# A change to a kernel

A Trainium2 kernel in Tile for eight cores. Each change is traced through the code before it is run; then its result is given, and at the end why.

## The inputs

From the reference program:

~~~python
kernel_name = 'mk_adj_preln_d1_adj_r2_c4dc38'
_drawn_inputs = setup_float32
def setup_float32(seed: int=0):
    np.random.seed(seed)
    _w = jnp.asarray
    def _rec_inputs():
        import jax
        import jax.numpy as jnp
        _gk = jax.random.key(0)
        x = 7.22e-05 + 1 * jax.random.normal(jax.random.fold_in(_gk, 1), (64, 128, 128), jnp.float32)
        _w = (1.0 + jnp.arange(128, dtype=jnp.float32)) ** (-0.5)
        _w = _w / _w.mean()
        _pij = jnp.clip(0.0625 * _w[:, None] * _w[None, :], 0.0, 1.0)
        _a = jax.random.uniform(jax.random.fold_in(_gk, 2), (64, 128, 128)) < _pij
        _af = _a.astype(jnp.float32)
        adj = _af
        _nm = jnp.ones((64, 128), dtype=bool)
        nodemask = jnp.where(_nm, 1.0, 0.0).astype(jnp.float32)
        return (x, adj, nodemask)
    x, adj, nodemask = _rec_inputs()
    def _L0_gnn_setup():
        import jax, jax.numpy as jnp
        import numpy as np
        B, N, D, C, L = (64, 256, 128, 128, 5)
        EDGE_P = 0.02
        def _gru_cell(m, h, w_ih, w_hh, b_ih, b_hh):
            gi = m @ w_ih.T + b_ih
            gh = h @ w_hh.T + b_hh
            i_r, i_z, i_n = jnp.split(gi, 3, axis=-1)
            h_r, h_z, h_n = jnp.split(gh, 3, axis=-1)
            r = jax.nn.sigmoid(i_r + h_r)
            z = jax.nn.sigmoid(i_z + h_z)
            n = jnp.tanh(i_n + r * h_n)
            return (1.0 - z) * n + z * h
        key = jax.random.key(0)
        ks = jax.random.split(key, 8)
        x = jax.random.normal(ks[0], (B, N, D), dtype=jnp.float32)
        adj = (jax.random.uniform(ks[1], (B, N, N)) < EDGE_P).astype(jnp.float32)
        mask = jnp.ones((B, N), dtype=jnp.float32)
        s = 1.0 / np.sqrt(C).astype(np.float32)
        weight = jax.random.uniform(ks[2], (L, C, C), minval=-s, maxval=s, dtype=jnp.float32)
        w_ih = jax.random.uniform(ks[3], (3 * C, C), minval=-s, maxval=s, dtype=jnp.float32)
        w_hh = jax.random.uniform(ks[4], (3 * C, C), minval=-s, maxval=s, dtype=jnp.float32)
        b_ih = jax.random.uniform(ks[5], (3 * C,), minval=-s, maxval=s, dtype=jnp.float32)
        b_hh = jax.random.uniform(ks[6], (3 * C,), minval=-s, maxval=s, dtype=jnp.float32)
        return dict(x=x, adj=adj, mask=mask, weight=weight, w_ih=w_ih, w_hh=w_hh, b_ih=b_ih, b_hh=b_hh)
    _L0_gnn_all = _L0_gnn_setup()
    _L0_gnn_in = {k: v for k, v in _L0_gnn_all.items() if k in ('weight', 'w_ih', 'w_hh', 'b_ih', 'b_hh')}
    del _L0_gnn_all
    return {'x': x, 'adj': adj, 'nodemask': nodemask, 'L0_gnn_weight': _L0_gnn_in['weight'], 'L0_gnn_w_ih': _L0_gnn_in['w_ih'], 'L0_gnn_w_hh': _L0_gnn_in['w_hh'], 'L0_gnn_b_ih': _L0_gnn_in['b_ih'], 'L0_gnn_b_hh': _L0_gnn_in['b_hh']}
def setup_float32(seed=0):
    import zlib
    import numpy as np
    out = dict(_drawn_inputs(seed))
    spreads = {}
    factors = {}
    for name, (base, spread) in spreads.items():
        noise = np.random.default_rng([zlib.crc32(name.encode()), seed]).standard_normal(out[name].shape)
        drawn = base * np.exp(spread * noise) if base else spread * noise
        out[name] = jnp.asarray(drawn.astype(out[name].dtype))
    for name, factor in factors.items():
        out[name] = (out[name] * factor).astype(out[name].dtype)
    return out
def setup_inputs():
    return {k: jnp.asarray(v).astype(jnp.bfloat16) for k, v in setup_float32(0).items()}
~~~

## The kernel

This version passes the check below.

~~~python
import concourse.tile as tile
from concourse import mybir, masks
from concourse.libnrt import ArmIdentity
from concourse.kernels.custom_comms.operand import get_peer_info
ACT = mybir.ActivationFunctionType
ALU = mybir.AluOpType
BF = mybir.dt.bfloat16
F32 = mybir.dt.float32
ENG = mybir.EngineType
SH = ("core_a", "core_b", "hbm")
def input_shard_spec():
    return {"x": (SH, None, None), "adj": (SH, None, None), "nodemask": (SH, None)}
def chip_pas(arm):
    base = arm.logical - arm.logical % 8
    by_logical = {ArmIdentity(k, n=128).logical: ArmIdentity(k, n=128).pa for k in range(128)}
    return [by_logical[base + r] for r in range(8)]
ORDER = """
bs0:D ve0:D bs2:D pow0:P dm:PE dm:PE dm:PE dm:PE dm:PE dm:PE dm:PE dm:PE dm:PE dm:PE whT:PE ap00:D ve2:P
ap01:D dm:PE dm:PE dm:PE dm:PE dm:PE dm:PE dm:PE tr0:PE whC:A pow2:P bs1:D ve1:P ev0:A wiT:PE a010:D pow1:P
ap20:D sm:PE dm:PE m00:PE ap21:D tr2:PE bs3:D ap11:D za00:PE ap10:D wiC:A a012:P mc00:A ra00:PE ag00:PE smc:A
ev2:A m02:PE tr1:PE hn00:PE ac00:A gz00:PE mc02:A a011:D ev1:D gr00:PE sz00:A ag02:PE ve3:P pow3:P sr00:A
m01:PE gi00:PE a013:P ap30:D mc01:A hn02:PE ac02:D ra02:PE ap31:D gr02:PE u00:P za02:PE sr02:A t00:D tr3:PE
gz02:PE ag01:PE na00:PE sz02:A n00:A gi02:PE ev3:D ra01:PE ac01:D t02:D m03:PE za01:PE gr01:PE v00:D mc03:A
gz01:PE hn01:PE sr01:A w00:P h00:D sz01:A ag03:PE na02:PE u02:P gi01:PE ac03:D ra03:PE m10:PE n02:A gr03:PE
za03:PE t01:D gz03:PE na01:PE w02:P mc10:A sr03:A ag10:PE hn03:PE sz03:A u01:P n01:A gi03:PE v02:D h02:D
za10:PE m12:PE ac10:D t03:D mc12:A gz10:PE v01:D w01:P ra10:PE gr10:PE ag12:PE na03:PE h01:D ac12:D hn10:PE
sz10:A gi10:PE m11:PE za12:PE sr10:A gz12:PE w03:P ra12:PE n03:A gr12:PE u03:P u10:P mc11:A t10:D sz12:A v03:D
hn12:PE ag11:PE h03:D ac11:D na10:PE gi12:PE w10:P sr12:A za11:PE t12:D w12:P m13:PE n10:A ra11:PE gz11:PE
hn11:PE u12:P v10:D gr11:PE mc13:A sz11:A sr11:A h10:D ag13:PE na12:PE gi11:PE ra13:PE ac13:D n12:A m20:PE
mc20:A za13:PE gr13:PE t11:D v12:D gz13:PE hn13:PE sr13:A w11:P ag20:PE na11:PE sz13:A gi13:PE n11:A h12:D
ac20:D u11:P ra20:PE m22:PE t13:D gr20:PE za20:PE mc22:A v11:D gz20:PE ag22:PE h11:D u13:P na13:PE w13:P
hn20:PE gi20:PE sr20:A sz20:A n13:A m21:PE ac22:D ra22:PE t20:D gr22:PE za22:PE mc21:A v13:D gz22:PE hn22:PE
ag21:PE sr22:A na20:PE h13:D ac21:D gi22:PE sz22:A m23:PE n20:A mc23:A u20:P t22:D v20:D za21:PE gz21:PE w20:P
ra21:PE w22:P gr21:PE ag23:PE sz21:A h20:D na22:PE sr21:A hn21:PE ac23:D n22:A gi21:PE u22:P m30:PE za23:PE
gz23:PE ra23:PE t21:D mc30:A gr23:PE v22:D ag30:PE h22:D sz23:A na21:PE hn23:PE gi23:PE w21:P sr23:A ac30:D
u21:P m32:PE ra30:PE gr30:PE t23:D n21:A za30:PE u23:P hn30:PE mc32:A sr30:A v21:D gz30:PE sz30:A gi30:PE
na23:PE ag32:PE ra32:PE n23:A h21:D m31:PE t30:D mc31:A w23:P u30:P za32:PE na30:PE ac32:D v23:D hn32:PE
gr32:PE n30:A h23:D ag31:PE gz32:PE gi32:PE hn31:PE ac31:D m33:PE sr32:A ra31:PE sz32:A gr31:PE w30:P za31:PE
v30:D t32:D h30:D mc33:A w32:P gz31:PE ag33:PE sr31:A sz31:A ac33:D na32:PE gi31:PE t31:D m40:PE n32:A mc40:A
za33:PE gz33:PE u32:P ra33:PE gr33:PE v32:D sz33:A hn33:PE ag40:PE h32:D sr33:A ac40:D na31:PE gi33:PE u31:P
m42:PE za40:PE t33:D n31:A gz40:PE ra40:PE gr40:PE hn40:PE v31:D mc42:A ag42:PE na33:PE w31:P sz40:A gi40:PE
h31:D sr40:A ac42:D za42:PE m41:PE ra42:PE t40:D n33:A gz42:PE gr42:PE mc41:A u33:P hn42:PE sz42:A w33:P
gi42:PE sr42:A ag41:PE na40:PE y40:P v33:D u40:D h33:D ac41:D ra41:PE m43:PE za41:PE gr41:PE w40:P t42:D
gz41:PE y42:P n40:A mc43:A hn41:PE v40:D sr41:A gi41:PE u42:P px0:PE na42:PE sz41:A n42:A w42:D h40:D ag43:PE
po0:PE ra43:PE za43:PE t41:D na41:PE px2:PE o0:A ac43:D y41:P hn43:PE snd0:P v42:D h42:D gr43:PE gz43:PE n41:A
gi43:PE w41:P sr43:A po2:PE u41:D o2:A v41:D t43:D h41:D sz43:A px1:PE na43:PE po1:PE n43:A y43:D snd2:P o1:A
w43:P u43:D v43:D h43:D px3a:PE px3b:PE po3b:PE snd1:P po3a:PE o3a:D o3b:A snd3:P
"""
def kernel(tc, ins, outs):
    nc = tc.nc
    with (
        tc.sbuf_pool(name="const", bufs=1) as cp,
        tc.sbuf_pool(name="work", bufs=4) as wp,
        tc.psum_pool(name="ps", bufs=2) as pp,
    ):
        ident = cp.tile([128, 128], BF, name="ident")
        masks.make_identity(nc, ident[:])
        ev = [cp.tile([128, 7, 256], BF, name=f"ev{g}") for g in range(4)]
        with tc.collective(replica_groups=[list(range(8))], shared_outs=[e[:] for e in ev], sems=4) as cc:
            body(tc, nc, cc, cp, wp, pp, ev, ident, ins, outs[0])
def body(tc, nc, cc, cp, wp, pp, ev, ident, ins, out):
    x, adj, mask = ins["x"], ins["adj"], ins["nodemask"]
    W, wih, whh = ins["L0_gnn_weight"], ins["L0_gnn_w_ih"], ins["L0_gnn_w_hh"]
    bih, bhh = ins["L0_gnn_b_ih"], ins["L0_gnn_b_hh"]
    B, L, NG, GB = 8, 5, 4, 2
    SPLIT = True
    C = GB * 128
    xr = cp.tile([128, NG, GB, 128], BF, name="xr")
    at = cp.tile([128, B, 128], BF, name="at")
    a01 = cp.tile([128, B, 128], BF, name="a01")
    wt = cp.tile([128, L, 128], BF, name="wt")
    wi = cp.tile([128, 3, 128], BF, name="wi")
    wh = cp.tile([128, 3, 128], BF, name="wh")
    wiT = cp.tile([128, 384], BF, name="wiT")
    whT = cp.tile([128, 384], BF, name="whT")
    sm = cp.tile([2, 384], BF, name="sm")
    ones = cp.tile([2, 1], BF, name="ones")
    smT = cp.tile([128, 4], F32, name="smT")
    warm = cp.tile([128, 1], F32, name="warm")
    wz = cp.tile([128, 512], BF, name="wz")
    mkb = cp.tile([128, B * 128], BF, name="mkb")
    stats = cp.tile([128, NG, GB, 6], F32, name="stats")
    mv = cp.tile([128, NG, GB, 2], F32, name="mv")
    rstd = cp.tile([128, NG, GB], F32, name="rstd")
    ve = cp.tile([128, NG, GB], F32, name="ve")
    nmr = cp.tile([128, NG, GB], F32, name="nmr")
    nhalf = cp.tile([128, B], F32, name="nhalf")
    h0 = cp.tile([128, NG, GB, 128], BF, name="h0")
    ot = [cp.tile([128, GB, 128], BF, name=f"ot{g}") for g in range(NG)]
    b_in, b_hn = smT[:, 2:3], smT[:, 3:4]
    xv = x.rearrange("(n b) j c -> n (b j) c", n=NG).rearrange("n (p s) c -> p n s c", s=GB)
    nc.vector.memset(wz[:], 0.0)
    nc.vector.memset(ones[:], 1.0)
    nc.sync.dma_start(out=xr[:, 0], in_=xv[:, 0])
    nc.scalar.dma_start(out=wh[:], in_=whh.rearrange("(p s) c -> p s c", s=3))
    nc.sync.dma_start(out=xr[:, 1:4], in_=xv[:, 1:4])
    nc.scalar.activation(warm[:], wz[:, 0:1], ACT.Sigmoid)
    nc.scalar.dma_start(out=wt[:, 0, :], in_=W[0])
    nc.sync.dma_start(out=sm[0:1, :], in_=bih.rearrange("(o p) -> o p", o=1))
    nc.scalar.dma_start(out=wi[:], in_=wih.rearrange("(p s) c -> p s c", s=3))
    nc.sync.dma_start(out=sm[1:2, :], in_=bhh.rearrange("(o p) -> o p", o=1))
    for b in range(0, B, GB):
        nc.sync.dma_start(out=at[:, b : b + GB, :], in_=adj[b : b + GB].rearrange("b i j -> i b j"))
    nc.sync.dma_start(out=wt[:, 1:3, :], in_=W[1:3].rearrange("l d e -> d l e"))
    nc.sync.dma_start(out=wt[:, 3:5, :], in_=W[3:5].rearrange("l d e -> d l e"))
    nc.sync.dma_start(out=mkb[:], in_=mask[:, :].flatten().partition_broadcast(128))
    V = {"D": nc.vector, "P": nc.gpsimd}
    E = {}
    def acopy(e, dst, src):
        if e == "A":
            nc.scalar.copy(dst, src)
        else:
            nc.vector.tensor_copy(dst, src)
    nc.gpsimd.memset(nhalf[:], -0.5)
    dmb = []
    def e_dm(e):
        if not dmb:
            dmb.append(pp.tile([128, C], F32, name="pw", tag="rz", bufs=2))
        nc.tensor.matmul(dmb[0][:], wz[:, 0:128], wz[:, 0:C], start=True, stop=True)
    E["dm"] = e_dm
    def ma(n, dt):
        return pp.tile([128, n], dt, name="ma", tag="ma", bufs=4)[:]
    def mm(out, lhs, rhs, start, stop):
        nc.tensor.matmul(out, lhs, rhs, start=start, stop=stop)
    def split(v, s):
        return v.rearrange("p (s c) -> p s c", s=s)
    def weights(nm, src, dst):
        box = {}
        def e_t(e):
            box["pt"] = split(ma(384, BF), 3)
            for s in range(3):
                nc.tensor.transpose(box["pt"][:, s, :], src[:, s, :], ident[:])
        def e_c(e):
            acopy(e, dst[:].rearrange("c (p s) -> c p s", s=3), box["pt"].rearrange("c s p -> c p s"))
        E[nm + "T"], E[nm + "C"] = e_t, e_c
    weights("wh", wh, whT)
    weights("wi", wi, wiT)
    bx0 = {}
    def e_sm(e):
        p = bx0["p"] = ma(4, F32)
        mm(p[:, 0:1], sm[:, 0:128], ones[:, 0:1], True, False)
        mm(p[:, 1:2], sm[:, 128:256], ones[:, 0:1], False, False)
        mm(p[:, 2:3], sm[0:1, 256:384], ones[0:1, 0:1], False, False)
        mm(p[:, 3:4], sm[:, 256:384], ident[0:2, 1:2], False, True)
    def e_smc(e):
        acopy(e, smT[:], bx0["p"])
    E["sm"], E["smc"] = e_sm, e_smc
    hs = {}
    def newh(g):
        hs[g] = wp.tile([128, C], BF, name=f"h{g}", tag=f"h{g}", bufs=3)
        return hs[g]
    def startup(g):
        def e_bs(e):
            for s in range(GB):
                nc.vector.bn_stats(stats[:, g, s, :], xr[:, g, s, :])
            for s in range(GB):
                nc.vector.bn_aggr(mv[:, g, s, :], stats[:, g, s, :])
        E[f"bs{g}"] = e_bs
        E[f"ve{g}"] = lambda e: V[e].tensor_scalar(ve[:, g, :], mv[:, g, :, 1], 1e-5, None, op0=ALU.add)
        def e_nm(e):
            if e == "D":
                nc.vector.scalar_tensor_tensor(nmr[:, g, :], mv[:, g, :, 0], -1.0, rstd[:, g, :], op0=ALU.mult, op1=ALU.mult)
            else:
                nc.gpsimd.tensor_scalar(nmr[:, g, :], mv[:, g, :, 0], -1.0, None, op0=ALU.mult)
                nc.gpsimd.tensor_mul(nmr[:, g, :], nmr[:, g, :], rstd[:, g, :])
        E[f"nm{g}"] = e_nm
        E[f"pow{g}"] = lambda e: nc.gpsimd.tensor_tensor(rstd[:, g, :], ve[:, g, :], nhalf[:, 0:GB], op=ALU.pow)
        def e_ap(e, s):
            if e == "A":
                nc.scalar.activation(h0[:, g, s, :], xr[:, g, s, :], ACT.Relu, bias=nmr[:, g, s : s + 1], scale=rstd[:, g, s : s + 1])
            else:
                nc.vector.tensor_scalar(h0[:, g, s, :], xr[:, g, s, :], mv[:, g, s, 0:1], rstd[:, g, s : s + 1],
                                        op0=ALU.subtract, op1=ALU.mult)
        for s in range(GB):
            E[f"ap{g}{s}"] = lambda e, s=s: e_ap(e, s)
        box = {}
        def e_tr(e):
            box["pt"] = split(ma(C, BF), GB)
            for s in range(GB):
                nc.tensor.transpose(box["pt"][:, s, :], h0[:, g, s, :], ident[:])
        def e_ev(e):
            src = box["pt"].rearrange("c s p -> c p s")
            dst = newh(g)[:].rearrange("c (p s) -> c p s", s=GB)
            if e == "A":
                nc.scalar.activation(dst, src, ACT.Relu)
            else:
                nc.vector.tensor_scalar(dst, src, 0.0, None, op0=ALU.max)
        E[f"tr{g}"], E[f"ev{g}"] = e_tr, e_ev
        gs = slice(g * GB, (g + 1) * GB)
        def e_a01(e):
            if e == "D":
                nc.vector.tensor_scalar(a01[:, gs, :], at[:, gs, :], 0.0, None, op0=ALU.not_equal)
            else:
                nc.gpsimd.tensor_scalar(a01[:, gs, :], at[:, gs, :], 0.0, 0.0, op0=ALU.is_equal, op1=ALU.is_equal)
        E[f"a01{g}"] = e_a01
    def layer(l, g):
        bx = {}
        k = f"{l}{g}"
        def T(nm):
            bx[nm] = wp.tile([128, C], BF, name=nm, bufs=6)
            return bx[nm][:]
        def e_m(e):
            bx["h"] = hs[g]
            bx["pm"] = ma(C, F32)
            for b in range(GB):
                nc.tensor.matmul(bx["pm"][:, b * 128 : (b + 1) * 128], bx["h"][:, b * 128 : (b + 1) * 128],
                                 wt[:, l, :], start=True, stop=True)
        def e_ag(e):
            bx["pa"] = ma(C, F32)
            for b in range(GB):
                nc.tensor.matmul(bx["pa"][:, b * 128 : (b + 1) * 128], bx["m"][:, b * 128 : (b + 1) * 128],
                                 a01[:, g * GB + b, :], start=True, stop=True)
        def e_ra(e):
            bx["pr"] = pp.tile([128, C], F32, name="pr", tag="rz", bufs=2)
            mm(bx["pr"][:], whT[:, 0:128], hs[g][:], True, False)
        def e_za(e):
            bx["pz"] = pp.tile([128, C], F32, name="pz", tag="rz", bufs=2)
            mm(bx["pz"][:], whT[:, 128:256], hs[g][:], True, False)
        def e_hn(e):
            bx["hi"] = pp.tile([128, 2, C], F32, name="phi", tag="hi", bufs=2)
            mm(bx["hi"][:, 0, :], whT[:, 256:384], hs[g][:], True, True)
        E["m" + k], E["ag" + k], E["ra" + k], E["za" + k], E["hn" + k] = e_m, e_ag, e_ra, e_za, e_hn
        E["mc" + k] = lambda e: acopy(e, T("m"), bx["pm"])
        E["ac" + k] = lambda e: acopy(e, T("a"), bx["pa"])
        E["gr" + k] = lambda e: mm(bx["pr"][:], wiT[:, 0:128], bx["a"][:], False, True)
        E["gz" + k] = lambda e: mm(bx["pz"][:], wiT[:, 128:256], bx["a"][:], False, True)
        E["gi" + k] = lambda e: mm(bx["hi"][:, 1, :], wiT[:, 256:384], bx["a"][:], True, False)
        E["sr" + k] = lambda e: nc.scalar.activation(T("r"), bx["pr"][:], ACT.Sigmoid, bias=smT[:, 0:1])
        E["sz" + k] = lambda e: nc.scalar.activation(T("z"), bx["pz"][:], ACT.Sigmoid, bias=smT[:, 1:2])
        E["t" + k] = lambda e: nc.vector.scalar_tensor_tensor(
            T("t"), bx["hi"][:, 0, :], b_hn, bx["r"][:], op0=ALU.add, op1=ALU.mult)
        E["na" + k] = lambda e: mm(bx["hi"][:, 1, :], ident[:], bx["t"][:], False, True)
        gm = slice(g * C, (g + 1) * C)
        E["y" + k] = lambda e: V[e].tensor_mul(T("z2"), bx["z"][:], mkb[:, gm])
        if l == L - 1:
            E["u" + k] = lambda e: V[e].tensor_sub(T("u"), mkb[:, gm], bx["z2"][:])
        else:
            E["u" + k] = lambda e: V[e].tensor_scalar(T("u"), bx["z"][:], -1.0, 1.0, op0=ALU.mult, op1=ALU.add)
        E["w" + k] = lambda e: V[e].tensor_mul(T("w"), bx["z2" if l == L - 1 else "z"][:], hs[g][:])
        E["n" + k] = lambda e: nc.scalar.activation(T("n"), bx["hi"][:, 1, :], ACT.Tanh, bias=b_in)
        E["v" + k] = lambda e: V[e].tensor_mul(T("v"), bx["u"][:], bx["n"][:])
        E["h" + k] = lambda e: V[e].tensor_add(newh(g)[:], bx["v"][:], bx["w"][:])
    def own(g):
        return ot[g][:].rearrange("p s c -> p (s c)")
    def dst(g):
        return out.rearrange("(r n b) j c -> n r (b j c)", r=8, n=NG)[g].rearrange("r (p f) -> p r f", p=128)
    seq = [int(w[3]) for w in ORDER.split() if w.startswith("snd")]
    def send(g):
        for arm in tc.SwitchCoreId([ENG.Pool], n=128):
            pas = chip_pas(arm)
            me = arm.logical % 8
            if me != 0:
                peer = get_peer_info(pas[me], pas[0])
                cc.remote_dma(ev[g][:, me - 1, :], own(g), remote_sem=cc.sems[g], pid=peer.peer_pid,
                              routing_id=peer.peer_routing_id, dma_engine_mask=peer.peer_dma_mask)
            elif g == seq[0]:
                cc.wait_entry_barrier(synchronizes=[t[:] for t in ev])
    def receive():
        for arm in tc.SwitchCoreId([ENG.Pool, ENG.SP], n=128):
            pas = chip_pas(arm)
            if arm.logical % 8 != 0:
                continue
            total = sum(get_peer_info(pas[r], pas[0]).peer_dma_mask.bit_count() for r in range(1, 8))
            def mine(g):
                nc.sync.dma_start(out=dst(g)[:, 0, :], in_=own(g))
            mine(seq[0])
            for n, g in enumerate(seq):
                if n + 1 < NG:
                    mine(seq[n + 1])
                cc.wait_inc(cc.sems[g], total, acquire=[ev[g][:]])
                nc.sync.dma_start(out=dst(g)[:, 1:8, :], in_=ev[g][:])
    def finish(g):
        bx = {}
        last = SPLIT and g == NG - 1
        def e_px(e, b):
            if last:
                bx[b] = ma(128, F32)
                mm(bx[b], ident[:], xr[:, g, b], True, False)
            else:
                bx[b] = split(ma(C, F32), GB)
                mm(bx[b], ident[:], xr[:, g], True, False)
        def e_po(e, b):
            hv = hs[g][:].rearrange("c (p s) -> c s p", s=GB)
            if last:
                mm(bx[b], hv[:, b, :], ident[:], False, True)
            else:
                for s in range(GB):
                    mm(bx[b][:, s, :], hv[:, s, :], ident[:], False, s == GB - 1)
        def e_o(e, b):
            acopy(e, ot[g][:, b] if last else ot[g][:], bx[b])
        for b, sb in enumerate(("a", "b") if last else ("",)):
            E[f"px{g}{sb}"] = lambda e, b=b: e_px(e, b)
            E[f"po{g}{sb}"] = lambda e, b=b: e_po(e, b)
            E[f"o{g}{sb}"] = lambda e, b=b: e_o(e, b)
        E[f"snd{g}"] = lambda e: send(g)
    for g in range(NG):
        startup(g)
        finish(g)
        for l in range(L):
            layer(l, g)
    with tc.manual_schedule(engines={ENG.PE, ENG.Activation, ENG.DVE, ENG.Pool}):
        for item in ORDER.split():
            name, e = item.split(":")
            E[name](e)
        receive()
~~~

## The check

Each version is built for the chip and then run in the instruction-level simulator with its race detector on. The run must end, and the outputs must be finite and agree with the reference within bounds. A version can fail by a data race, a semaphore race, a deadlock, NaN or inf, wrong values, a read of memory that it has not written, or a refusal by the build. The simulator fills memory that was never written with NaN and refuses most reads of bytes that still belong to an earlier tile. Tile gives a tile its slot at its first write; tiles of one tag take their slots in the order in which the code first writes them, while other ready work may be reordered; a deadlock over slots is found when the kernel is built. The race detector takes semaphore waits and drains, with what follows from them, as order. Queue order serves between TensorE's matmuls and transposes, except in the row-tile case below; on another engine it does not order a compute instruction's write after an earlier compute instruction's read, whatever the distance. It also counts as data races, when nothing orders them, two engines on one PSUM bank and 32-partition quadrant, reads included; two matmuls from different row tiles of one tiling mode into one bank and quadrant; and two Pool instructions in which different Q7 cores both read or both write the same 16 partitions, the cores being counted from each operand's start partition. A wait on an engine's compute instruction covers its earlier compute instructions. Most reads of SBUF or PSUM bytes last written under another tensor's name are refused, padding included.

## Change 1, to the kernel above

~~~diff
--- before.py
+++ after.py
@@ -15,36 +15,36 @@
     by_logical = {ArmIdentity(k, n=128).logical: ArmIdentity(k, n=128).pa for k in range(128)}
     return [by_logical[base + r] for r in range(8)]
 ORDER = """
-bs0:D ve0:D bs2:D pow0:P dm:PE dm:PE dm:PE dm:PE dm:PE dm:PE dm:PE dm:PE dm:PE dm:PE whT:PE ap00:D ve2:P
-ap01:D dm:PE dm:PE dm:PE dm:PE dm:PE dm:PE dm:PE tr0:PE whC:A pow2:P bs1:D ve1:P ev0:A wiT:PE a010:D pow1:P
-ap20:D sm:PE dm:PE m00:PE ap21:D tr2:PE bs3:D ap11:D za00:PE ap10:D wiC:A a012:P mc00:A ra00:PE ag00:PE smc:A
-ev2:A m02:PE tr1:PE hn00:PE ac00:A gz00:PE mc02:A a011:D ev1:D gr00:PE sz00:A ag02:PE ve3:P pow3:P sr00:A
-m01:PE gi00:PE a013:P ap30:D mc01:A hn02:PE ac02:D ra02:PE ap31:D gr02:PE u00:P za02:PE sr02:A t00:D tr3:PE
-gz02:PE ag01:PE na00:PE sz02:A n00:A gi02:PE ev3:D ra01:PE ac01:D t02:D m03:PE za01:PE gr01:PE v00:D mc03:A
-gz01:PE hn01:PE sr01:A w00:P h00:D sz01:A ag03:PE na02:PE u02:P gi01:PE ac03:D ra03:PE m10:PE n02:A gr03:PE
-za03:PE t01:D gz03:PE na01:PE w02:P mc10:A sr03:A ag10:PE hn03:PE sz03:A u01:P n01:A gi03:PE v02:D h02:D
-za10:PE m12:PE ac10:D t03:D mc12:A gz10:PE v01:D w01:P ra10:PE gr10:PE ag12:PE na03:PE h01:D ac12:D hn10:PE
-sz10:A gi10:PE m11:PE za12:PE sr10:A gz12:PE w03:P ra12:PE n03:A gr12:PE u03:P u10:P mc11:A t10:D sz12:A v03:D
-hn12:PE ag11:PE h03:D ac11:D na10:PE gi12:PE w10:P sr12:A za11:PE t12:D w12:P m13:PE n10:A ra11:PE gz11:PE
-hn11:PE u12:P v10:D gr11:PE mc13:A sz11:A sr11:A h10:D ag13:PE na12:PE gi11:PE ra13:PE ac13:D n12:A m20:PE
-mc20:A za13:PE gr13:PE t11:D v12:D gz13:PE hn13:PE sr13:A w11:P ag20:PE na11:PE sz13:A gi13:PE n11:A h12:D
-ac20:D u11:P ra20:PE m22:PE t13:D gr20:PE za20:PE mc22:A v11:D gz20:PE ag22:PE h11:D u13:P na13:PE w13:P
-hn20:PE gi20:PE sr20:A sz20:A n13:A m21:PE ac22:D ra22:PE t20:D gr22:PE za22:PE mc21:A v13:D gz22:PE hn22:PE
-ag21:PE sr22:A na20:PE h13:D ac21:D gi22:PE sz22:A m23:PE n20:A mc23:A u20:P t22:D v20:D za21:PE gz21:PE w20:P
-ra21:PE w22:P gr21:PE ag23:PE sz21:A h20:D na22:PE sr21:A hn21:PE ac23:D n22:A gi21:PE u22:P m30:PE za23:PE
-gz23:PE ra23:PE t21:D mc30:A gr23:PE v22:D ag30:PE h22:D sz23:A na21:PE hn23:PE gi23:PE w21:P sr23:A ac30:D
-u21:P m32:PE ra30:PE gr30:PE t23:D n21:A za30:PE u23:P hn30:PE mc32:A sr30:A v21:D gz30:PE sz30:A gi30:PE
-na23:PE ag32:PE ra32:PE n23:A h21:D m31:PE t30:D mc31:A w23:P u30:P za32:PE na30:PE ac32:D v23:D hn32:PE
-gr32:PE n30:A h23:D ag31:PE gz32:PE gi32:PE hn31:PE ac31:D m33:PE sr32:A ra31:PE sz32:A gr31:PE w30:P za31:PE
-v30:D t32:D h30:D mc33:A w32:P gz31:PE ag33:PE sr31:A sz31:A ac33:D na32:PE gi31:PE t31:D m40:PE n32:A mc40:A
-za33:PE gz33:PE u32:P ra33:PE gr33:PE v32:D sz33:A hn33:PE ag40:PE h32:D sr33:A ac40:D na31:PE gi33:PE u31:P
-m42:PE za40:PE t33:D n31:A gz40:PE ra40:PE gr40:PE hn40:PE v31:D mc42:A ag42:PE na33:PE w31:P sz40:A gi40:PE
-h31:D sr40:A ac42:D za42:PE m41:PE ra42:PE t40:D n33:A gz42:PE gr42:PE mc41:A u33:P hn42:PE sz42:A w33:P
-gi42:PE sr42:A ag41:PE na40:PE y40:P v33:D u40:D h33:D ac41:D ra41:PE m43:PE za41:PE gr41:PE w40:P t42:D
-gz41:PE y42:P n40:A mc43:A hn41:PE v40:D sr41:A gi41:PE u42:P px0:PE na42:PE sz41:A n42:A w42:D h40:D ag43:PE
-po0:PE ra43:PE za43:PE t41:D na41:PE px2:PE o0:A ac43:D y41:P hn43:PE snd0:P v42:D h42:D gr43:PE gz43:PE n41:A
-gi43:PE w41:P sr43:A po2:PE u41:D o2:A v41:D t43:D h41:D sz43:A px1:PE na43:PE po1:PE n43:A y43:D snd2:P o1:A
-w43:P u43:D v43:D h43:D px3a:PE px3b:PE po3b:PE snd1:P po3a:PE o3a:D o3b:A snd3:P
+bs0:D ve0:P pow0:P dm:PE dm:PE dm:PE dm:PE dm:PE dm:PE dm:PE dm:PE dm:PE dm:PE whT:PE bs2:D ve2:P ap01:D dm:PE
+dm:PE dm:PE dm:PE dm:PE sm:PE ap00:D whC:A dm:PE tr0:PE pow2:P smc:A ev0:A bs3:D ve3:P a010:D wiT:PE ap21:D
+pow3:P ap20:D bs1:D dm:PE dm:PE m00:PE wiC:A ra00:PE tr2:PE mc00:A a011:P ev2:A ap31:D hn00:PE za00:PE ap30:D
+a012:D a013:D ve1:P ag00:PE ac00:A m02:PE hn02:PE tr3:PE pow1:P gr00:PE mc02:A ev3:D gz00:PE ag02:PE ap11:D
+ra02:PE sr00:A m03:PE ap10:D ac02:A gi00:PE mc03:A sz00:A za02:PE tr1:PE t00:D gr02:PE ag03:PE ev1:D sr02:A
+u00:P na00:PE gi02:PE n00:A gz02:PE w00:P m01:PE ac03:D t02:D ra03:PE gr03:PE za03:PE sz02:A v00:D hn03:PE
+mc01:D na02:PE gi03:PE sr03:A u02:P gz03:PE h00:D t03:D n02:A ra01:PE v02:D ag01:PE w02:P sz03:A ac01:A
+za01:PE m10:PE hn01:PE na03:PE mc10:D ra10:PE w03:P h02:D gr01:PE ag10:PE u03:D m12:PE n03:A v03:P ac10:D
+gi01:PE sr01:A t01:D mc12:A gz01:PE hn10:PE sz01:A gr10:PE ag12:PE za10:PE h03:D na01:PE ac12:D gi10:PE
+gz10:PE sr10:A m13:PE ra12:PE u01:P gr12:PE n01:A za12:PE t10:D w01:P sz10:A sr12:A na10:PE hn12:PE v01:D
+mc13:D n10:A h01:D gi12:PE t12:D gz12:PE ag13:PE m11:PE ra13:PE sz12:A za13:PE ac13:D w10:P u10:P u12:D mc11:A
+v10:P na12:PE hn13:PE n12:A ag11:PE gr13:PE sr13:A w12:D ra11:PE gz13:PE ac11:D v12:D hn11:PE sz13:A gi13:PE
+h10:P gr11:PE sr11:A t13:D za11:PE gi11:PE m20:PE ra20:PE h12:P gz11:PE w13:D t11:D u13:P na13:PE mc20:A
+sz11:A m22:PE mc22:D za20:PE n13:A ag20:PE na11:PE ag22:PE ac20:D hn20:PE gr20:PE n11:A v13:D ac22:A u11:P
+ra22:PE gz20:PE v11:D w11:P gi20:PE hn22:PE h13:P gr22:PE gi22:PE h11:D sr20:A t20:D sz20:A m21:PE za22:PE
+mc21:D sr22:A m23:PE ra21:PE na20:PE mc23:A t22:D gz22:PE w20:P ag21:PE n20:A za21:PE ag23:PE ac21:D u20:P
+na22:PE hn21:PE sz22:A gr21:PE u22:P n22:A gz21:PE sr21:A ra23:PE v20:D ac23:D gi21:PE gr23:PE h20:D sz21:A
+hn23:PE za23:PE gz23:PE v22:D w22:P m30:PE sr23:A t21:D gi23:PE na21:PE w21:P sz23:A ra30:PE h22:D mc30:D
+t23:D m32:PE za30:PE ag30:PE u21:P n21:A u23:P ra32:PE v21:D na23:PE w23:P hn30:PE mc32:A ag32:PE ac30:A n23:A
+h21:D ac32:D gr30:PE m31:PE gz30:PE gi30:PE mc31:D v23:P sr30:A gr32:PE hn32:PE t30:D za32:PE gz32:PE ag31:PE
+na30:PE gi32:PE sz30:A sr32:A h23:D m33:PE ra31:PE ac31:D sz32:A gr31:PE za31:PE u30:P n30:A w30:P za33:PE
+mc33:A t32:D gz31:PE ag33:PE w32:P na32:PE v30:D hn31:PE gi31:PE sr31:A h30:D ac33:D m40:PE sz31:A n32:A
+mc40:A u32:P w31:P ra33:PE gz33:PE gr33:PE sz33:A t31:D hn33:PE gi33:PE ag40:PE v32:D na31:PE sr33:A za40:PE
+h32:D ac40:D ra40:PE m42:PE gz40:PE u31:P n31:A mc42:A t33:D gr40:PE za42:PE hn40:PE v31:D ag42:PE u33:D
+sz40:A w33:P y40:P na33:PE sr40:A gi40:PE h31:D ra42:PE m41:PE ac42:D za41:PE t40:D n33:A mc41:A v33:D gz42:PE
+gr42:PE hn42:PE u40:P sz42:A gi42:PE w40:D sr42:A ag41:PE na40:PE n40:A ra41:PE h33:D m43:PE ac41:D za43:PE
+gr41:PE mc43:A gz41:PE t42:D y42:P hn41:PE sr41:A gi41:PE v40:D ag43:PE na42:PE px0:PE u42:D w42:P h40:D
+po0:PE sz41:A t41:D ra43:PE na41:PE y41:P n42:A ac43:D o0:A v42:D snd0:P h42:D hn43:PE n41:A gz43:PE u41:D
+gr43:PE sr43:A gi43:PE v41:D t43:D px2:PE po2:PE px1:PE o2:A w41:P h41:D na43:PE po1:PE snd2:P sz43:A n43:A
+o1:A y43:D u43:D v43:D px3b:PE w43:P h43:D px3a:PE po3a:PE o3a:A po3b:PE snd1:P o3b:A snd3:P
 """
 def kernel(tc, ins, outs):
     nc = tc.nc
@@ -115,11 +115,11 @@
     dmb = []
     def e_dm(e):
         if not dmb:
-            dmb.append(pp.tile([128, C], F32, name="pw", tag="rz", bufs=2))
+            dmb.append(pp.tile([128, C], F32, name="pw", tag="rz", bufs=3))
         nc.tensor.matmul(dmb[0][:], wz[:, 0:128], wz[:, 0:C], start=True, stop=True)
     E["dm"] = e_dm
     def ma(n, dt):
-        return pp.tile([128, n], dt, name="ma", tag="ma", bufs=4)[:]
+        return pp.tile([128, n], dt, name="ma", tag="ma", bufs=3)[:]
     def mm(out, lhs, rhs, start, stop):
         nc.tensor.matmul(out, lhs, rhs, start=start, stop=stop)
     def split(v, s):
@@ -211,10 +211,10 @@
                 nc.tensor.matmul(bx["pa"][:, b * 128 : (b + 1) * 128], bx["m"][:, b * 128 : (b + 1) * 128],
                                  a01[:, g * GB + b, :], start=True, stop=True)
         def e_ra(e):
-            bx["pr"] = pp.tile([128, C], F32, name="pr", tag="rz", bufs=2)
+            bx["pr"] = pp.tile([128, C], F32, name="pr", tag="rz", bufs=3)
             mm(bx["pr"][:], whT[:, 0:128], hs[g][:], True, False)
         def e_za(e):
-            bx["pz"] = pp.tile([128, C], F32, name="pz", tag="rz", bufs=2)
+            bx["pz"] = pp.tile([128, C], F32, name="pz", tag="rz", bufs=3)
             mm(bx["pz"][:], whT[:, 128:256], hs[g][:], True, False)
         def e_hn(e):
             bx["hi"] = pp.tile([128, 2, C], F32, name="phi", tag="hi", bufs=2)
~~~

### Trace

1. Hunks. ORDER is rewritten: emission order changes, and some items move engine (ve0 to Pool, ve2 still Pool, a011 to Pool, a012 and a013 to DVE, v03, v10, v23, h10, h12, h13 to Pool, several mc/ac swapped between Activation and DVE, o3a to Activation). The `pw` tile gets `tag="rz", bufs=3`. `ma` gets `bufs=3`. `pr` and `pz` get `bufs=3`. `hi` keeps 2.

2. PSUM space. Each tile pads to one bank, and `phi` is 2*256*4 = 2048 bytes, exactly one. The banks were 4+2+2 = 8 and are now 3+3+2 = 8. All three rz call sites carry 3, so the tag is consistent. It fits exactly.

3. Is any name missing or used before its producer? ORDER is also build order, so `bx[...]` and `hs[g]` bind at emission. Group 0, layer 0 runs: ra00, za00, ag00, ac00, gr00, gz00, sr00, gi00, sz00, t00, u00, na00, n00, w00, v00, h00, and m10 only later. Group 1, layer 1 runs: m11, mc11, ag11, ra11, ac11, hn11, gr11, sr11, za11, gi11, gz11, t11, sz11, na11, n11, u11, v11, w11, h11, then m21. Group 3, layer 4 has h33 before m43 and za43, and y43, u43, v43, w43 before h43. In layer 4 every y precedes its u and w.

4. `w` and `ra` read `hs[g]` at emission, so a w after its own h would read the wrong h. The late ones are w22 (`v22:D w22:P ... h22:D`), w32 (`w32:P na32 v30 ... h32`), w41 (`w41:P h41:D`) and w43 (`w43:P h43:D`). All precede. No gate read is displaced.

5. Startup: bs0, ve0, pow0, then ap01 and ap00, then tr0; pow2 before ap21 and ap20; pow3 before ap31 and ap30; bs1, ve1, pow1, then ap11, ap10, tr1, ev1. whC precedes ra00, wiC precedes gr00, smc precedes sr00, and each a01 precedes its ag. Nothing is read unwritten.

6. Can three ma slots deadlock? It cannot if, for each allocation n, the readers of n-3 are emitted earlier. First trips: whT, sm, tr0, wiT. whC comes before wiT. m00 needs smc, present. tr2 needs ev0, present. ag00 needs wiC, present. m02 needs mc00, tr3 needs ev2, ag02 needs ac00: all earlier. m03 needs mc02, tr1 needs ev3, ag03 needs ac02, m01 needs mc03: all earlier.

7. Middle trip of ma: m30, m32, ag30, ag32, m31. ag32 needs mc30, emitted before; m31 needs mc32, before; ag31 needs ac30, before. Last: ag42, m41, ag41, m43, ag43, px0, px2, px1, px3b, px3a. m43 needs ac42, ag43 needs mc41, px0 needs ac41, px2 needs mc43, px1 needs ac43, px3b needs o0, px3a needs o2. Each is emitted first. No cycle.

8. rz: pw, ra00, za00, ra02. ra02 takes pw's slot; the last dm stands just before m00, so pw has no later access. za02 needs sr00, ra03 needs sz00, za03 needs sr02, ra01 needs sz02, za01 needs sr03, ra10 needs sz03, za10 needs sr01, ra12 needs sz01: each appears earlier.

9. Middle and last of rz: the order ra32, za32, ra31, za31, za33, ra33 is inverted for group 3. za33 needs sz32, which stands before za31. ra33 needs sr31, za40 needs sz31, ra40 needs sz33, za42 needs sr33, ra42 needs sz40, za41 needs sr40, ra41 needs sz42, za43 needs sr42, ra43 needs sr41 (`hn41:PE sr41:A gi41:PE`, ahead of `ra43:PE`). All closed.

10. hi with two slots: hn03 needs n00, hn01 needs n02, hn10 needs n03, hn12 needs n01, hn13 needs n10, hn11 needs n12, hn20 needs n13, hn22 needs n11. Later hn31 needs n30, hn40 needs n31, hn41 needs n40, hn43 needs n42. All earlier in ORDER.

11. Zero regions. The PSUM page of the Trainium skill says `first_mm` clears the bits of the whole bank, so an hn between its gi and na would make na overwrite gi. hn03, hn21, hn31, hn43 each precede their gi, as do the rest; building gi also needs `bx["hi"]`, which hn creates. ra/gr, za/gz and px/po pairs hold a bank alone. Sums survive.

12. New Pool operands: v, h, a011 and ve read and write SBUF only. `hi`, `pm`, `pa` are never given to P; o3a on Activation is a plain PSUM copy. These are legal. Pool chains such as v10 to h10 start at partition 0 on all 128 partitions, so each Q7 core reads what it wrote itself.

13. New same-engine reuse: h10 on Pool reads w10's slot, and w has six slots. The w order is 00, 02, 03, 01, 10, 12, 13, 11, 20, 22, 21, so w21 on Pool overwrites it. Is that write after the read? w21 reads z21 from sz21, which waits for gz21 on PE, behind m20, which reads h10's result and so waits for h10. Closed through PE.

14. Likewise u20 on Pool reuses u03's slot, read by v03 on Pool. u20 waits sz20, sz20 waits PE, and PE passed m13, which waited h03, which waited v03. u21 over u10 (read by v10:P) closes through h10 and m20. w23 over w12 (read by h12:P) closes through m22. The six-slot counts never hold more than about four live tiles, since a group's next layer starts after its h.

15. h slots are three: h10, h12 and h13 take the third, unused slot; h20 takes ev0's, whose readers were emitted long before.

16. Sends: the order is still 0, 2, 1, 3, so `seq` and `receive` are unchanged. o0 precedes snd0, o2 precedes snd2, o1 precedes snd1, o3a and o3b precede snd3. Pool's later w41 and w43 feed nothing that snd0 awaits, so no cycle arises.

17. Weighing: no cycle, no lost name, no altered sum and no illegal operand appears. The riskiest new access is w21 on Pool over the slot that h10 read on Pool, closed by m20 waiting for h10 ahead of gz21 and sz21. The slot change 4/2 to 3/3 fits the new order at each allocation. The forecast is a pass.

Verdict before the run: it passes the check (chance of passing: 93 in 100).

### Result

The version passed the check.

## Why change 1 passed

A near version deadlocked:

~~~text
concourse.bass_interp.DeadlockException: Deadlock detected!
Tile pr_239 (needed by I-240, InstMatmult from kernel.py::124) is waiting for a slot of tag 'rz' of pool 'ps' (bufs=2); all of that tag's slots are held by pw_170, pz_232.
If the tiles on a line above must be live at the same time, raise bufs= for their tag or give some of them another tag.
Core 0, ins I-242, InstMatmult from kernel.py::211 deadlocked waiting for instruction I-240, InstMatmult from kernel.py::124 to start in instruction I-242
Core 0, ins I-243, InstMatmult from kernel.py::211 deadlocked waiting for instruction I-242, InstMatmult from kernel.py::211 to start in instruction I-243
[cut]
~~~

From that version to this one:

~~~diff
--- before.py
+++ after.py
@@ -16,34 +16,34 @@
     return [by_logical[base + r] for r in range(8)]
 ORDER = """
-bs0:D ve0:D bs2:D pow0:P dm:PE dm:PE dm:PE dm:PE dm:PE dm:PE dm:PE dm:PE dm:PE dm:PE whT:PE ap00:D ve2:P
-ap01:D dm:PE dm:PE dm:PE dm:PE dm:PE dm:PE dm:PE tr0:PE whC:A pow2:P bs1:D ve1:P ev0:A wiT:PE a010:D pow1:P
-ap20:D sm:PE dm:PE m00:PE ap21:D tr2:PE bs3:D ap11:D za00:PE ap10:D wiC:A a012:P mc00:A ra00:PE ag00:PE smc:A
-ev2:A dm:PE m02:PE tr1:PE hn00:PE ac00:A gz00:PE mc02:A a011:D ev1:D gr00:PE sz00:A ag02:PE ve3:P pow3:P
-sr00:A m01:PE gi00:PE a013:P ap30:D mc01:A hn02:PE ac02:D ra02:PE ap31:D gr02:PE u00:P za02:PE sr02:A t00:D
-tr3:PE gz02:PE ag01:PE na00:PE sz02:A n00:A gi02:PE ev3:D ra01:PE ac01:D t02:D m03:PE za01:PE gr01:PE v00:D
-mc03:A gz01:PE hn01:PE sr01:A w00:P h00:D sz01:A ag03:PE na02:PE u02:P gi01:PE ac03:D ra03:PE m10:PE n02:A
-gr03:PE za03:PE t01:D gz03:PE na01:PE w02:P mc10:A sr03:A ag10:PE hn03:PE sz03:A u01:P n01:A gi03:PE v02:D
-h02:D za10:PE m12:PE ac10:D t03:D mc12:A gz10:PE v01:D w01:P ra10:PE gr10:PE ag12:PE na03:PE h01:D ac12:D
-hn10:PE sz10:A gi10:PE m11:PE za12:PE sr10:A gz12:PE w03:P ra12:PE n03:A gr12:PE u03:P u10:P mc11:A t10:D
-sz12:A v03:D hn12:PE ag11:PE h03:D ac11:D na10:PE gi12:PE w10:P sr12:A za11:PE t12:D w12:P m13:PE n10:A
-ra11:PE gz11:PE hn11:PE u12:P v10:D gr11:PE mc13:A sz11:A sr11:A h10:D ag13:PE na12:PE gi11:PE ra13:PE ac13:D
-n12:A m20:PE mc20:A za13:PE gr13:PE t11:D v12:D gz13:PE hn13:PE sr13:A w11:P ag20:PE na11:PE sz13:A gi13:PE
-n11:A h12:D ac20:D u11:P ra20:PE m22:PE t13:D gr20:PE za20:PE mc22:A v11:D gz20:PE ag22:PE h11:D u13:P na13:PE
-w13:P hn20:PE gi20:PE sr20:A sz20:A n13:A m21:PE ac22:D ra22:PE t20:D gr22:PE za22:PE mc21:A v13:D gz22:PE
-hn22:PE ag21:PE sr22:A na20:PE h13:D ac21:D gi22:PE sz22:A m23:PE n20:A mc23:A u20:P t22:D v20:D za21:PE
-gz21:PE w20:P ra21:PE w22:P gr21:PE ag23:PE sz21:A h20:D na22:PE sr21:A hn21:PE ac23:D n22:A gi21:PE u22:P
-m30:PE za23:PE gz23:PE ra23:PE t21:D mc30:A gr23:PE v22:D ag30:PE h22:D sz23:A na21:PE hn23:PE gi23:PE w21:P
-sr23:A ac30:D u21:P m32:PE ra30:PE gr30:PE t23:D n21:A za30:PE u23:P hn30:PE mc32:A sr30:A v21:D gz30:PE
-sz30:A gi30:PE na23:PE ag32:PE ra32:PE n23:A h21:D m31:PE t30:D mc31:A w23:P u30:P za32:PE na30:PE ac32:D
-v23:D hn32:PE gr32:PE n30:A h23:D ag31:PE gz32:PE gi32:PE hn31:PE ac31:D m33:PE sr32:A ra31:PE sz32:A gr31:PE
-w30:P za31:PE v30:D t32:D h30:D mc33:A w32:P gz31:PE ag33:PE sr31:A sz31:A ac33:D na32:PE gi31:PE t31:D m40:PE
-n32:A mc40:A za33:PE gz33:PE u32:P ra33:PE gr33:PE v32:D sz33:A hn33:PE ag40:PE h32:D sr33:A ac40:D na31:PE
-gi33:PE u31:P m42:PE za40:PE t33:D n31:A gz40:PE ra40:PE gr40:PE hn40:PE v31:D mc42:A ag42:PE na33:PE w31:P
-sz40:A gi40:PE h31:D sr40:A ac42:D za42:PE m41:PE ra42:PE t40:D n33:A gz42:PE gr42:PE mc41:A u33:P hn42:PE
-sz42:A w33:P gi42:PE sr42:A ag41:PE na40:PE y40:P v33:D u40:D h33:D ac41:D ra41:PE m43:PE za41:PE gr41:PE
-w40:P t42:D gz41:PE y42:P n40:A mc43:A hn41:PE v40:D sr41:A gi41:PE u42:P px0:PE na42:PE sz41:A n42:A w42:D
-h40:D ag43:PE po0:PE ra43:PE za43:PE t41:D na41:PE px2:PE o0:A ac43:D y41:P hn43:PE snd0:P v42:D h42:D gr43:PE
-gz43:PE n41:A gi43:PE w41:P sr43:A po2:PE u41:D o2:A v41:D t43:D h41:D sz43:A px1:PE na43:PE po1:PE n43:A
-y43:D snd2:P o1:A w43:P u43:D v43:D h43:D px3a:PE px3b:PE po3b:PE snd1:P po3a:PE o3a:D o3b:A snd3:P
+bs0:D ve0:P pow0:P dm:PE dm:PE dm:PE dm:PE dm:PE dm:PE dm:PE dm:PE dm:PE dm:PE whT:PE bs2:D ve2:P ap01:D dm:PE
+dm:PE dm:PE dm:PE dm:PE sm:PE ap00:D whC:A dm:PE tr0:PE pow2:P smc:A ev0:A bs3:D ve3:P a010:D wiT:PE ap21:D
+pow3:P ap20:D bs1:D dm:PE dm:PE m00:PE wiC:A ra00:PE tr2:PE mc00:A a011:P ev2:A ap31:D hn00:PE za00:PE ap30:D
+a012:D a013:D ve1:P ag00:PE ac00:A m02:PE hn02:PE tr3:PE pow1:P gr00:PE mc02:A ev3:D gz00:PE ag02:PE ap11:D
+ra02:PE sr00:A m03:PE ap10:D ac02:A gi00:PE mc03:A sz00:A za02:PE tr1:PE t00:D gr02:PE ag03:PE ev1:D sr02:A
+u00:P na00:PE gi02:PE n00:A gz02:PE w00:P m01:PE ac03:D t02:D ra03:PE gr03:PE za03:PE sz02:A v00:D hn03:PE
+mc01:D na02:PE gi03:PE sr03:A u02:P gz03:PE h00:D t03:D n02:A ra01:PE v02:D ag01:PE w02:P sz03:A ac01:A
+za01:PE m10:PE hn01:PE na03:PE mc10:D ra10:PE w03:P h02:D gr01:PE ag10:PE u03:D m12:PE n03:A v03:P ac10:D
+gi01:PE sr01:A t01:D mc12:A gz01:PE hn10:PE sz01:A gr10:PE ag12:PE za10:PE h03:D na01:PE ac12:D gi10:PE
+gz10:PE sr10:A m13:PE ra12:PE u01:P gr12:PE n01:A za12:PE t10:D w01:P sz10:A sr12:A na10:PE hn12:PE v01:D
+mc13:D n10:A h01:D gi12:PE t12:D gz12:PE ag13:PE m11:PE ra13:PE sz12:A za13:PE ac13:D w10:P u10:P u12:D mc11:A
+v10:P na12:PE hn13:PE n12:A ag11:PE gr13:PE sr13:A w12:D ra11:PE gz13:PE ac11:D v12:D hn11:PE sz13:A gi13:PE
+h10:P gr11:PE sr11:A t13:D za11:PE gi11:PE m20:PE ra20:PE h12:P gz11:PE w13:D t11:D u13:P na13:PE mc20:A
+sz11:A m22:PE mc22:D za20:PE n13:A ag20:PE na11:PE ag22:PE ac20:D hn20:PE gr20:PE n11:A v13:D ac22:A u11:P
+ra22:PE gz20:PE v11:D w11:P gi20:PE hn22:PE h13:P gr22:PE gi22:PE h11:D sr20:A t20:D sz20:A m21:PE za22:PE
+mc21:D sr22:A m23:PE ra21:PE na20:PE mc23:A t22:D gz22:PE w20:P ag21:PE n20:A za21:PE ag23:PE ac21:D u20:P
+na22:PE hn21:PE sz22:A gr21:PE u22:P n22:A gz21:PE sr21:A ra23:PE v20:D ac23:D gi21:PE gr23:PE h20:D sz21:A
+hn23:PE za23:PE gz23:PE v22:D w22:P m30:PE sr23:A t21:D gi23:PE na21:PE w21:P sz23:A ra30:PE h22:D mc30:D
+t23:D m32:PE za30:PE ag30:PE u21:P n21:A u23:P ra32:PE v21:D na23:PE w23:P hn30:PE mc32:A ag32:PE ac30:A n23:A
+h21:D ac32:D gr30:PE m31:PE gz30:PE gi30:PE mc31:D v23:P sr30:A gr32:PE hn32:PE t30:D za32:PE gz32:PE ag31:PE
+na30:PE gi32:PE sz30:A sr32:A h23:D m33:PE ra31:PE ac31:D sz32:A gr31:PE za31:PE u30:P n30:A w30:P za33:PE
+mc33:A t32:D gz31:PE ag33:PE w32:P na32:PE v30:D hn31:PE gi31:PE sr31:A h30:D ac33:D m40:PE sz31:A n32:A
+mc40:A u32:P w31:P ra33:PE gz33:PE gr33:PE sz33:A t31:D hn33:PE gi33:PE ag40:PE v32:D na31:PE sr33:A za40:PE
+h32:D ac40:D ra40:PE m42:PE gz40:PE u31:P n31:A mc42:A t33:D gr40:PE za42:PE hn40:PE v31:D ag42:PE u33:D
+sz40:A w33:P y40:P na33:PE sr40:A gi40:PE h31:D ra42:PE m41:PE ac42:D za41:PE t40:D n33:A mc41:A v33:D gz42:PE
+gr42:PE hn42:PE u40:P sz42:A gi42:PE w40:D sr42:A ag41:PE na40:PE n40:A ra41:PE h33:D m43:PE ac41:D za43:PE
+gr41:PE mc43:A gz41:PE t42:D y42:P hn41:PE sr41:A gi41:PE v40:D ag43:PE na42:PE px0:PE u42:D w42:P h40:D
+po0:PE sz41:A t41:D ra43:PE na41:PE y41:P n42:A ac43:D o0:A v42:D snd0:P h42:D hn43:PE n41:A gz43:PE u41:D
+gr43:PE sr43:A gi43:PE v41:D t43:D px2:PE po2:PE px1:PE o2:A w41:P h41:D na43:PE po1:PE snd2:P sz43:A n43:A
+o1:A y43:D u43:D v43:D px3b:PE w43:P h43:D px3a:PE po3a:PE o3a:A po3b:PE snd1:P o3b:A snd3:P
 """
 def kernel(tc, ins, outs):
@@ -116,9 +116,9 @@
     def e_dm(e):
         if not dmb:
-            dmb.append(pp.tile([128, C], F32, name="pw", tag="rz", bufs=2))
+            dmb.append(pp.tile([128, C], F32, name="pw", tag="rz", bufs=3))
         nc.tensor.matmul(dmb[0][:], wz[:, 0:128], wz[:, 0:C], start=True, stop=True)
     E["dm"] = e_dm
     def ma(n, dt):
-        return pp.tile([128, n], dt, name="ma", tag="ma", bufs=4)[:]
+        return pp.tile([128, n], dt, name="ma", tag="ma", bufs=3)[:]
     def mm(out, lhs, rhs, start, stop):
         nc.tensor.matmul(out, lhs, rhs, start=start, stop=stop)
@@ -212,8 +212,8 @@
                                  a01[:, g * GB + b, :], start=True, stop=True)
         def e_ra(e):
-            bx["pr"] = pp.tile([128, C], F32, name="pr", tag="rz", bufs=2)
+            bx["pr"] = pp.tile([128, C], F32, name="pr", tag="rz", bufs=3)
             mm(bx["pr"][:], whT[:, 0:128], hs[g][:], True, False)
         def e_za(e):
-            bx["pz"] = pp.tile([128, C], F32, name="pz", tag="rz", bufs=2)
+            bx["pz"] = pp.tile([128, C], F32, name="pz", tag="rz", bufs=3)
             mm(bx["pz"][:], whT[:, 128:256], hs[g][:], True, False)
         def e_hn(e):
~~~

The place where the near version failed is the `rz` tag at startup. The dummy tile `pw`, made once by `e_dm`, holds a slot until the last `dm` item has run, and `ra00` and `za00` want slots of the same tag.

In the near version `za00:PE` and `ra00:PE` come before one more `dm` item, the one in `ev2:A dm:PE m02:PE`. With `bufs=2`, `pw_170` and `pz_232` hold both slots, so `pr_239` must wait for `pw`. That release needs the late `dm`, which stands behind `ra00` on the TensorE queue of the manual schedule. The message names exactly these three tiles; the two matmuls it lists next, I-242 and I-243, are likely `ag00`, queued behind.

In the passing version the last dummies are in `bs1:D dm:PE dm:PE m00:PE wiC:A ra00:PE`, before any gate tile. Three `rz` slots also hold `pw`, `ra00` and `za00` together; `ra02` is the first to reuse `pw`'s slot. The kernel before the change had only two slots, but its last `dm` stood in `sm:PE dm:PE m00:PE`, ahead of `za00`.

The deciding rule, a slot is freed only after its tile's last access, comes from the message and the code. The bank taken from `ma` brings no deadlock: in `ORDER` each `ma` tile comes after the reader of the tile three before it.

On a chip. No chip run of this version is shown, and a pass in the simulator leaves that open.

The trace in hindsight. The forecast was right. Step 8 decided it: it placed the last `dm` before `m00` and gave `pw`'s slot to `ra02`. Steps 6 and 7 closed the loss of one `ma` slot.

Recounted: banks 3+3+2 = 8; `px3a` waits for `o2`; `ra43` waits for `sr41`; `w21` is the eleventh `w` and reuses `w10`, the fifth; `u20` is the ninth `u` and reuses `u03`, the third.

Step 17 put `w21` first as the riskiest access, while the near run points to `pw`; step 8 had already covered that. The pass settles for the checker the doubts about Pool reuse in steps 13 and 14.

To carry over. When a hand-written order or a PSUM tag's `bufs` changes, find the last use of each long-lived tile in the tag, warm-up tiles included, and check that it is issued before the allocation that needs its slot.
